# A change to a kernel

A Trainium2 kernel in raw Bass. Each change is traced through the code before it is run; then its result is given, and at the end why.

## The inputs

From the reference program:

~~~python
kernel_name = 'mk_flamingo_gated_d1_seqx_r8_a998d9'
~~~

The reference program's inputs, by name, type and shape:

~~~text
x: float32 [4, 256, 256]
ctx_1024: float32 [4, 256, 128]
g_xattn: float32 [1]
g_ffn: float32 [1]
L0_xattn_in_proj_w: float32 [256, 128]
L0_xattn_conv_w: float32 [256, 4]
L0_xattn_conv_b: float32 [256]
L0_xattn_x_proj_w: float32 [40, 256]
L0_xattn_dt_proj_w: float32 [256, 8]
L0_xattn_dt_proj_b: float32 [256]
L0_xattn_A_log: float32 [256, 16]
L0_xattn_D: float32 [256]
L0_ffn_gate_w: float32 [256, 8]
L0_ffn_w0: float32 [8, 256, 512]
L0_ffn_w1: float32 [8, 256, 512]
L0_ffn_wo: float32 [8, 512, 256]
L0_ffn_decoder_segment_ids: int32 [4, 256]
L0_ffn_decoder_positions: int32 [4, 256]
~~~

## The kernel

This version passes the check below. Parts that the changes do not touch are left out, as marked.

~~~python
from contextlib import ExitStack
import numpy as np
import concourse.bass as bass
from concourse import mybir
F32 = mybir.dt.float32
F32R = mybir.dt.float32r
I32 = mybir.dt.int32
U32 = mybir.dt.uint32
ALU = mybir.AluOpType
ACT = mybir.ActivationFunctionType
AX_X = mybir.AxisListType.X
P = 128
B, L, DX = 4, 256, 256
DM, DI, DS, DC, DR = 128, 256, 16, 4, 8
E, MH, TOPK = 8, 512, 2
TOK = B * L
NBLK = TOK // P
NQ = 2
QB = B // NQ
QT = QB * L
QBLK = QT // P
NT = NQ * DS * 2
SLOTS = (TOK * TOPK - E) // P + E
EPS = 1e-5
GATE_AT = (34, 35)
SUM_AT, DELTA_AT, DU_AT = ((11, 13, 15), (17, 18, 19)), (20, 24), (22, 29)
TURN_X_AT, X_OUT_AT, BASE_AT, BASE_OUT_AT = (25, 25, 46, 54), (30, 30, 51, 59), (31, 60, 61), 36
ADD_X_AT, ADD_GZ_AT, X2_OUT_AT = (37, 38), (39, 40), (44, 45)
ROUTER_AT, LOGITS_AT, STATS_AT, MEAN_AT = (47, 48), 53, (46, 47, 48, 49, 51), 57
# ... lines 30 to 45 stand in the diff
    stack = ExitStack()
    with stack:
        def sb(name, shape, dt=F32):
            return stack.enter_context(nc.sbuf_tensor(name, shape, dt))
        def sem(name):
            return stack.enter_context(nc.semaphore(name))
        at_W = -(-nc.sbuf_base // 32) * 32
        W0 = sb("W0", [P, E, 2, MH])
        W1 = sb("W1", [P, E, 2, MH])
        WO = sb("WO", [P, E, 4, DX])
        at_W0_hi = nc.sbuf_base
# ... lines 57 to 65 left out
        sp_relu, sp_ln, sp_rest = ([early_part(QT) for h in range(2)] for _ in range(3))
        flat = lambda t: t.rearrange("p a b -> p (a b)")
        for terms, buf in ((sp_relu, flat(ctx_sb)), (sp_ln, tapw.rearrange("p h k d -> p (h k d)")), (sp_rest, flat(ctxT))):
            terms += [buf[:, h * QT:(h + 1) * QT] for h in range(2)]
# ... lines 70 to 72 left out
        at_W1_hi = nc.sbuf_base
        free_W1 = sb("free_W1", [P, 6, 2, MH])
        BC = sb("BC", [P, NQ, QT], F32R)
        xT = sb("xT", [P, 2, QT])
        assert at_W1_hi - at_W0_hi == nc.sbuf_base - at_W1_hi == E * 2 * MH * 4
        in_WO = lambda n: WO[:, 2 * n:2 * n + 2, :, :]
        delta_sb, du_sb = (in_WO(n).rearrange("p e k n -> p (e k n)").rearrange("p (q h t) -> p q h t", q=NQ, h=2) for n in (0, 1))
        zs = in_WO(2).rearrange("p e k n -> p (e k n)").rearrange("p (t d) -> p t d", t=NBLK)
        C_rep = in_WO(3).rearrange("p e k n -> p (e k n)").rearrange("p (r t) -> p r t", r=C_RING)
        sel = sb("sel", [P, 2 * DS], F32R)
        at_dA = nc.sbuf_base
# ... lines 84 to 91 stand in the diff
        at_xs = nc.sbuf_base
# ... lines 93 to 98 stand in the diff
        before = sb("before", [P, P])
        Aneg = sb("Aneg", [P, 2, DS])
        xprojT = sb("xprojT", [P, 2, BC_LO + 2 * DS])
        dtw_sb = sb("dtw_sb", [P, 2, DR])
        dtwT = sb("dtwT", [DR, 2, P])
        convw = sb("convw", [P, 2, DC])
        cols = sb("cols", [P, 3, 2])
# ... lines 106 to 116 left out
        lg = sb("lg", [P, QT])
        xproj_sb = lg[0:DR + 2 * DS, 0:DX]
        diag_D = lg[:, DX:2 * DX].rearrange("p (h e) -> p h e", h=2)
# ... lines 120 to 126 left out
        result_id = sb("result_id", [P, NQ, TOPK, QBLK])
        iota_row = sb("iota_row", [P, P])
        spare_id = sb("spare_id", [P, 1])
        hot = sb("hot", [P, NQ, TOPK, QBLK, E])
# ... lines 131 to 140 left out
        iota_c = sb("iota_c", [P, 1, COLS])
        slot_f = sb("slot_f", [P, SLOTS])
        slot_tab = sb("slot_tab", [P, SLOTS], I32)
        picked = sb("picked", [P, NQ, TOPK, QBLK, E])
        rank_f = sb("rank_f", [P, NQ, TOPK, QBLK])
        rank_i = sb("rank_i", [P, NQ, TOPK, QBLK], U32)
        row_i = sb("row_i", [P, NQ, TOPK, QBLK], U32)
        tile_i = sb("tile_i", [P, NQ, TOPK, QBLK], U32)
        spare = sb("spare", [P, COLS])
        y_at = sb("y_at", [P, COLS], U32)
        x_at = sb("x_at", [P, COLS], U32)
        gap = sb("gap", [P, NBLK])
        egap = sb("egap", [P, NBLK])
        eden = sb("eden", [P, NBLK])
        wts = sb("wts", [P, NQ, TOPK, QBLK])
        w_at = sb("w_at", [P, COLS])
        sp_exp = [dA[:, h, :] for h in range(2)] + [tapwT[:, h, :, :].rearrange("p k e -> p (k e)") for h in range(2)]
        delta, du = ([t[:, q, h, :] for q in range(NQ) for h in range(2)] for t in (delta_sb, du_sb))
# ... lines 159 to 169 stand in the diff
        WO_hi, WO_lo = ([overlay(f"{n}{i}", [P, 4, DX], at + b * 4 * DX * 4) for i, at in enumerate((at_u, at_xs))]
                        for n, b in (("WO_hi", 0), ("WO_lo", 1)))
        xT_hi, xT_lo = ([t[:, i, :, :] for i in range(2)] for t in (xT_hi_t, xT_lo_t))
        W0_hi, W1_hi = overlay("W0_hi", [P, E, 2, MH], at_W0_hi), overlay("W1_hi", [P, E, 2, MH], at_W1_hi)
        W0_lo, W1_lo = overlay("W0_lo", [P, E, 2, MH], at_W), overlay("W1_lo", [P, E, 2, MH], at_W + E * 2 * MH * 4)
        y_tile = [lg[:, i * DX:(i + 1) * DX] for i in range(2)]
        dt_w = xT[:, 0, :].rearrange("p (h e) -> p h e", h=2)
        PD = [stack.enter_context(nc.psum_tensor(f"PD{i}", [P, 512], F32)) for i in range(2)]
        PU = [stack.enter_context(nc.psum_tensor(f"PU{i}", [P, 512], F32)) for i in range(2)]
        PY = stack.enter_context(nc.psum_tensor("PY", [P, 2, QT], F32))
        PZ = [stack.enter_context(nc.psum_tensor(f"PZ{i}", [P, 512], F32)) for i in range(2)]
        bank = [PD[0][:, :], PD[1][:, :], PU[0][:, :], PU[1][:, :], PY[:, 0, :], PY[:, 1, :], PZ[0][:, :], PZ[1][:, :]]
        xprojT_ps = [bank[3][:, h * 64:h * 64 + DR + 2 * DS] for h in range(2)]
# ... lines 183 to 189 left out
        XD = [bank[i][0:BC_LO + 2 * DS, :] for i in (4, 7)]
        DEC, BCR = bank[0:2], bank[2:4]
# ... lines 192 to 194 left out
        x_rows = nc.dram_tensor("x_rows", [TOK, DX], F32, kind="Internal").ap()
        ld = {n: sem("ld_" + n) for n in ("ctx", "inw", "convw", "small", "cols", "gate", "A", "x0", "x1", "gates", "w0", "w1", "wo")}
        consts = sem("consts")
        tapw_ok, ctxT_ps, ctxT_ok, ctxT_act, tapT_ps, tapT_ok = map(sem, ("tapw_ok", "ctxT_ps", "ctxT_ok", "ctxT_act", "tapT_ps", "tapT_ok"))
        smallT_ps, small_ok, Aexp_ok, Aneg_ok, sel_ok = map(sem, ("smallT_ps", "small_ok", "Aexp_ok", "Aneg_ok", "sel_ok"))
        tanh_ok, stats_ok, ln_var, rstd_ok, nmr_ok, zs_ok = map(sem, ("tanh_ok", "stats_ok", "ln_var", "rstd_ok", "nmr_ok", "zs_ok"))
        inwT_ps_ok, inwT_ok, xi_ps = map(sem, ("inwT_ps_ok", "inwT_ok", "xi_ps"))
        taps_ok = {(q, h): sem(f"taps_ok{q}{h}") for q, h in ((0, 0), (1, 0), (1, 1))}
        conv_ps, u_ok, xd_ps, dt_ok, bc_hi, bc_lo, draw_ps, abs_ok, relu_ok, sp_exp_ok, sp_ln_ok, one_plus, rest_ok = map(
            sem, ("conv_ps", "u_ok", "xd_ps", "dt_ok", "bc_hi", "bc_lo", "draw_ps", "abs_ok", "relu_ok", "sp_exp_ok", "sp_ln_ok",
                  "one_plus", "rest_ok"))
        delta_ok, du_ok = sem("delta_ok"), sem("du_ok")
# ... lines 207 to 212 stand in the diff
            sem, ("x_stored", "row_hot_ok", "slot_id_ok", "table_ps", "y_at_ok", "x_at_ok"))
        x2_ok, stats2_ok, ln_var2, rstd2_ok, nmr2_ok, xn_ok, logit_ps = map(
            sem, ("x2_ok", "stats2_ok", "ln_var2", "rstd2_ok", "nmr2_ok", "xn_ok", "logit_ps"))
        gc_ok, xT_turned, xT_kept, base_ps, base_kept = map(
            sem, ("gc_ok", "xT_turned", "xT_kept", "base_ps", "base_kept"))
        route, mask_ok, rank_ps, egap_ok, slots_ok = map(
            sem, ("route", "mask_ok", "rank_ps", "egap_ok", "slots_ok"))
        W_hi_ok, W_lo_pool, W_lo_dve, xT_split = map(sem, ("W_hi_ok", "W_lo_pool", "W_lo_dve", "xT_split"))
        x2_dve, last_hc, mask_sum, count_ps = map(sem, ("x2_dve", "last_hc", "mask_sum", "count_ps"))
        w_hi_ok, w_lo_ok = sem("w_hi_ok"), sem("w_lo_ok")
        gap_ok = sem("gap_ok")
        nmr2_pool, mean_neg = sem("nmr2_pool"), sem("mean_neg")
        neg_ok = sem("neg_ok")
        eps_ok = sem("eps_ok")
        dtwT_ok, dt_w_made, dt_w_ok, first_tap, base_ok = map(sem, ("dtwT_ok", "dt_w_made", "dt_w_ok", "first_tap", "base_ok"))
        base_pool, relu_act = sem("base_pool"), sem("relu_act")
        x_in = [sem("x_in0"), sem("x_in1")]
        xT_ps, xT_ok, g_ps, u_ps, silu_ok, hid_ok, hidT_ps, hidT_ok, hidT_split, WO_ok, WO_split, y_ps, y_sb = map(
            sem, ("xT_ps", "xT_ok", "g_ps", "u_ps", "silu_ok", "hid_ok", "hidT_ps", "hidT_ok", "hidT_split", "WO_ok", "WO_split",
                  "y_ps", "y_sb"))
        y_out = [sem("y_out0"), sem("y_out1")]
# ... lines 234 to 239 stand in the diff
        def hi_part(i):
            w, e, k = SPLITS[i]
            return (W0_hi, W1_hi)[w][:, e, k, :]
        def lo_part(i):
            w, e, k = SPLITS[i]
            return (W0_lo, W1_lo)[w][:, e, k, :]
        @block.sync
        def _(sp):
            sp.dma_start(ctx_sb.rearrange("p (b r) d -> p b r d", r=2), ctx_1024.rearrange("b (p r) d -> p b r d", p=P)).then_inc(ld["ctx"], 16)
            sp.dma_start(inw, in_proj_w.rearrange("(p h) d -> p h d", p=P)).then_inc(ld["inw"], 16)
            for q in range(NQ):
                sp.dma_start(xs[:, q * QBLK:(q + 1) * QBLK, :].rearrange("p (b r) d -> p b r d", r=2),
                             x[q * QB:(q + 1) * QB].rearrange("b (p r) d -> p b r d", p=P)).then_inc(ld[f"x{q}"], 16)
            sp.dma_start(gate_sb[:, :, :], gate_w.rearrange("(p k) e -> p k e", p=P)).then_inc(ld["gate"], 16)
            sp.dma_start(Aneg[:, :, :], A_log.rearrange("(p h) n -> p h n", p=P)).then_inc(ld["A"], 16)
            for i, gv in enumerate((g_xattn, g_ffn)):
                sp.dma_start(gates[:, i:i + 1], gv.rearrange("(a n) -> a n", a=1).to_broadcast((P, 1))).then_inc(ld["gates"], 16)
            sp.wait_ge(ld["small"], 16 * 2)
            sp.wait_ge(ld["cols"], 16 * 3)
            sp.wait_ge(ld["gate"], 16)
            sp.wait_ge(ld["x1"], 16)
            for e in range(E):
                sp.dma_start(W1[:, e, :, :], w1[e].rearrange("(k p) m -> p k m", p=P)).then_inc(ld["w1"], 16)
            for e in range(E):
                sp.dma_start(W0[:, e, :, :], w0[e].rearrange("(k p) m -> p k m", p=P)).then_inc(ld["w0"], 16)
            def store_rows(q):
                sp.wait_ge(xn_ok, QBLK * (q + 1))
                sp.dma_start(x_rows[q * QT:(q + 1) * QT, :].rearrange("(b p r) d -> p b r d", p=P, r=2),
                             xn[:, q * QBLK:(q + 1) * QBLK, :].rearrange("p (b r) d -> p b r d", r=2)).then_inc(x_stored, 16)
            def store_pair(b):
                sp.wait_ge(xn_ok, 2 * b + 2)
                sp.dma_start(x_rows[b * L:(b + 1) * L, :].rearrange("(p r) d -> p r d", r=2), xn[:, 2 * b:2 * b + 2, :]).then_inc(x_stored, 16)
            def store_x2(q):
                sp.wait_ge(x2_ok, QB + q)
                if q:
                    sp.wait_ge(x2_dve, 1)
                sp.dma_start(out[q * QT:(q + 1) * QT, :].rearrange("(b p r) d -> p b r d", p=P, r=2),
                             xs[:, q * QBLK:(q + 1) * QBLK, :].rearrange("p (b r) d -> p b r d", r=2)).then_inc(stored, 16)
            def load_WO(n):
                for e in range(2 * n, 2 * n + 2):
                    sp.dma_start(WO[:, e, :, :], wo[e].rearrange("(k p) n -> p k n", p=P)).then_inc(ld["wo"], 16)
# ... lines 281 to 287 stand in the diff
            load_WO(3)
            store_rows(0)
            sp.wait_ge(x2_ps, NQ * QB)
            load_WO(2)
            store_pair(2)
            store_pair(3)
            store_x2(1)
            for i in range(2):
                sp.wait_ge(y_out[i], 16 * ((SLOTS + 1 - i) // 2))
        @block.gpsimd
        def _(pool):
            pool.memset(ident[:, :], 0.0).then_inc(consts, 1)
            pool.wait_ge(consts, 1)
            pool.affine_select(out=ident[:, :], in_=ident[:, :], compare_op=ALU.not_equal, fill=1.0, base=0,
# ... lines 302 to 304 left out
            pool.tensor_tensor(sel[:, :], ident[:, BC_HI:BC_HI + 2 * DS], ident[:, BC_LO:BC_LO + 2 * DS], ALU.add).then_inc(sel_ok, 1)
# ... lines 306 to 312 left out
            for tab, pattern in ((iota_e, [[0, QBLK], [1, E]]), (iota_c, [[0, 1], [1, COLS]]), (iota_k, [[0, E], [P, NBLK]]),
# ... lines 314 to 318 left out
            for q in range(NQ):
                pool.iota(result_id[:, q, :, :].rearrange("p k (b r) -> p k b r", r=2), pattern=[[0, TOPK], [L, QB], [1, 2]], base=q * QT + 1,
# ... lines 321 to 332 left out
            for h in range(2):
                pool.tensor_scalar(diag_D[:, h, :], ident[:, :], cols[:, 2, h:h + 1], None, ALU.mult).then_inc(diag_ok, 1)
            pool.wait_ge(relu_act, 1)
            pool.wait_ge(rest_ok, 2)
            pool.tensor_tensor(sp_relu[1], sp_relu[1], sp_rest[1], ALU.subtract).then_inc(base_pool, 1)
            def drive_input(c):
                pool.wait_ge(delta_copied, c - 1)
                pool.wait_ge(u_ok, 2 * NQ)
                pool.tensor_tensor(du[c], delta[c], u[:, c // 2, c % 2, :], ALU.mult).then_inc(du_pool, 1)
# ... lines 342 to 357 stand in the diff
                        pool.wait_ge(mean_neg, 1)
                        pool.tensor_scalar(nmr[:, 0:QBLK], nmr[:, 0:QBLK], -1.0, None, ALU.mult).then_inc(nmr2_pool, 1)
            times_C(0, DU_AT[0])
            drive_input(2)
            times_C(DU_AT[0], DU_AT[1])
            drive_input(3)
            times_C(DU_AT[1], NT - 1)
            pool.wait_ge(x_stored, 16 * (NQ + 1))
            pool.wait_ge(x_at_ok, 1)
            def x_gather(s):
                if s >= 2:
                    pool.wait_ge(xT_ps, s - 1)
                pool.indirect_dma_start(out=x_tile[s % 2], out_offset=None, in_=x_rows,
                                        in_offset=bass.IndirectOffsetOnAxis(ap=x_at[:, s:s + 1], axis=0)).then_inc(x_in[s % 2], 16)
            for s in range(4):
                x_gather(s)
            pool.wait_ge(stored, 16 * NQ)
            pool.wait_ge(y_at_ok, 1)
# ... lines 376 to 381 stand in the diff
                pool.indirect_dma_start(out=out, out_offset=bass.IndirectOffsetOnAxis(ap=y_at[:, s:s + 1], axis=0),
                                        in_=y_tile[s % 2], in_offset=None, compute_op=ALU.add).then_inc(y_out[s % 2], 16)
        @block.scalar
        def _(act):
            act.dma_start(convw[:, :, :], conv_w.rearrange("(p h) k -> p h k", p=P)).then_inc(ld["convw"], 16)
            act.dma_start(xproj_sb[:, :], x_proj_w).then_inc(ld["small"], 16)
            act.dma_start(dtw_sb[:, :, :], dt_proj_w.rearrange("(p h) r -> p h r", p=P)).then_inc(ld["small"], 16)
# ... lines 389 to 392 left out
            act.activation(inwT, inwT_ps, ACT.Copy).then_inc(inwT_ok, 1)
            act.wait_ge(ctxT_ps, 2 * QB * NQ)
            act.wait_ge(ctxT_ok, 1)
            act.activation(ctxT[:, QB:, DC - 1:].rearrange("p b (l r) -> p b r l", r=2),
                           bank[5].rearrange("p (b r l) -> p b r l", b=QB, r=2), ACT.Copy).then_inc(ctxT_act, 1)
            act.wait_ge(tapT_ps, 1)
            act.activation(tapwT[:, 1, :, :].rearrange("p k e -> p (k e)"), bank[7], ACT.Copy).then_inc(tapT_ok, 1)
            act.wait_ge(ld["convw"], 16)
            def start_taps(q, h):
                act.wait_ge(xi_ps, 2 * q + h - (1 if q else 0) + 1)
                act.activation(u[:, q, h, :], XI[q, h], ACT.Copy, scale=convw[:, h, DC - 1:DC]).then_inc(first_tap, 1)
# ... lines 404 to 411 left out
            act.activation(dtwT[:, :, :].rearrange("r h e -> r (h e)"), bank[3][0:DR, P:3 * P], ACT.Copy).then_inc(dtwT_ok, 1)
# ... lines 413 to 419 left out
            act.activation(dt_w.rearrange("p h e -> p (h e)"), dt_w_ps, ACT.Copy).then_inc(dt_w_ok, 1)
            for h in range(2):
                src = xprojT_ps[h][:, DR:DR + 2 * DS].rearrange("p (o n) -> p o n", o=1).to_broadcast((P, 2, 2 * DS))
                act.activation(xprojT[:, h, BC_HI:].rearrange("p (r n) -> p r n", r=2), src, ACT.Copy).then_inc(small_ok, 1)
# ... lines 424 to 428 left out
            def x2_out(b):
                act.wait_ge(x2_ps, b + 1)
                act.activation(xs[:, 2 * b:2 * b + 2, :].rearrange("p t d -> p (t d)"), PZ[b % QB][:, :], ACT.Copy).then_inc(x2_ok, 1)
            def delta_out(c):
                act.wait_ge(delta_ps, c - 1)
                act.activation(delta[c], DRAW[c], ACT.Copy).then_inc(delta_copied, 1)
            def x_out(q, k):
# ... lines 436 to 438 left out
                act.activation(xT[:, k, :], PZ[k][:, :], ACT.Copy).then_inc(xT_kept, 1)
            def base_out(q):
                act.wait_ge(base_ps, q + 1)
                act.activation(base[:, q * QBLK:(q + 1) * QBLK, :].rearrange("p t e -> p (t e)"), PZ[0][:, 0:QBLK * E], ACT.Copy).then_inc(base_kept, 1)
            def upper(i):
                act.activation(hi_part(i), whole_part(i), ACT.Copy).then_inc(W_hi_ok, 1)
# ... lines 445 to 485 left out
            def rows_hi(q):
                act.wait_ge(xd_ps, q + 1)
                act.wait_ge(consts, 3)
                act.activation(BC[0:BC_LO + 2 * DS, q, :], XD[q], ACT.Copy).then_inc(bc_hi, 1)
            def spread_C(pair):
                act.wait_ge(c_ps, pair + 1)
# ... lines 492 to 497 stand in the diff
                    for i in range(2 * NQ):
                        if n == X_OUT_AT[i]:
                            x_out(i // 2, i % 2)
                    if n == BASE_OUT_AT:
                        base_out(0)
                    if n in DELTA_AT:
                        delta_out(2 + DELTA_AT.index(n))
                    if n == ROOT_AT:
                        root(0)
                    if n in X2_OUT_AT:
                        x2_out(X2_OUT_AT.index(n))
                    if n in SPLIT_AT:
                        if n == SPLIT_AT[0]:
                            act.wait_ge(ld["w1"], 16 * E)
                        if SPLITS[SPLIT_AT.index(n)] == (0, 0, 0):
                            act.wait_ge(ld["w0"], 16 * E)
                            act.wait_ge(delta_copied, 2)
                            act.wait_ge(one_plus, 2 * NQ)
# ... lines 516 to 521 stand in the diff
                    if n >= 2:
                        act.wait_ge(scan_done, n - 1)
                    act.activation(DEC[n % 2].rearrange("p (b l) -> p b l", b=QB)[:, :, 1:L],
                                   delta[2 * q + h].rearrange("p (b l) -> p b l", b=QB)[:, :, 1:L],
                                   ACT.Exp, scale=Aneg[:, h, pair % DS:pair % DS + 1]).then_inc(exp_done, 1)
                    if n == 0:
                        spread_C(0)
            def root(q):
                cut = slice(q * QBLK, (q + 1) * QBLK)
# ... lines 531 to 568 left out
            decay(16, NT)
            base_out(1)
            act.wait_ge(exp_done, NT)
# ... lines 572 to 575 left out
            act.wait_ge(b_ps, NT // 2)
            act.wait_ge(c_ps, NT // 2)
            normed(range(QBLK))
            for i in range(EARLY + len(UPPER_AT), EARLY + 9):
                upper(i)
            x2_out(3)
            for i in range(EARLY + 9, len(SPLITS)):
# ... lines 583 to 591 left out
            def xT_out(s, i):
                act.wait_ge(xT_ps, s + 1)
                if not (isinstance(s, int) and s < 2):
                    act.wait_ge(u_ps, s - 1)
                act.activation(xT_hi[i].rearrange("p k t -> p (k t)"), bank[6][:, i * DX:(i + 1) * DX], ACT.Copy).then_inc(xT_ok, 1)
            def silu(s, i):
                act.wait_ge(g_ps, s + 1)
                if not (isinstance(s, int) and s < 2):
                    act.wait_ge(hidT_ps, s - 1)
                act.activation(hid[:, i, :], bank[i][:, :], ACT.Silu).then_inc(silu_ok, 1)
            def hidT_out(s, i):
                act.wait_ge(hidT_ps, s + 1)
                if not (isinstance(s, int) and s < 1):
                    act.wait_ge(y_ps, s)
                act.activation(hidT_hi[:, :, :].rearrange("p k t -> p (k t)"), bank[4 + i], ACT.Copy).then_inc(hidT_ok, 1)
            def WO_out(s, i):
                expert = act.value_load(slot_tab[0:1, bass.ds(s, 1)], min_val=0, max_val=E - 1)
                if not (isinstance(s, int) and s < 2):
                    act.wait_ge(y_ps, s - 1)
                for h in range(2):
                    cut = slice(2 * h, 2 * h + 2)
                    act.activation(WO_hi[i][:, cut, :].rearrange("p k n -> p (k n)"),
                                   WO[:, bass.ds(expert, 1), cut, :].rearrange("p o k n -> p (o k n)"), ACT.Copy).then_inc(WO_ok, 1)
            def y_out_of_bank(s, i, reused):
# ... lines 616 to 618 left out
                act.activation(y_tile[i], bank[7][:, i * DX:(i + 1) * DX], ACT.Copy,
                               scale=w_at[:, bass.ds(s, 1)]).then_inc(y_sb, 1)
            def expert_tile(s, i, reused):
                hidT_out(s, i)
                if not (isinstance(s, int) and s + 2 >= SLOTS):
                    xT_out(s + 2, i)
                if not (isinstance(s, int) and s < 1):
                    y_out_of_bank(s - 1, 1 - i, reused)
                if not (isinstance(s, int) and s + 1 >= SLOTS):
# ... lines 628 to 646 left out
        def _(pe):
            pe.wait_ge(consts, 2)
            for _ in range(8):
                pe.matmul(bank[3][:, 0:P], ident[:, :], ident[:, :], start=True, stop=True)
            pe.wait_ge(ld["ctx"], 16)
            for t in range(NBLK):
                pe.transpose(bank[4 + t // 4][:, (t % 4) * P:(t % 4 + 1) * P], ctx_sb[:, t, :], ident[:, :]).then_inc(ctxT_ps, 1)
            pe.wait_ge(ld["inw"], 16)
            for h in range(2):
                mm = pe.transpose(inwT_ps[:, h * P:(h + 1) * P], inw[:, h, :], ident[:, :])
            mm.then_inc(inwT_ps_ok, 1)
            pe.wait_ge(tapw_ok, DC)
            for k in range(DC):
                mm = pe.transpose(bank[7][:, k * P:(k + 1) * P], tapw[:, 1, k, :], ident[:, :])
# ... lines 661 to 670 left out
            for h in range(2):
                pe.transpose(dtwT_ps[h], dtw_sb[:, h, :], ident[:, :])
            for h in range(2):
                mm = pe.transpose(xprojT_ps[h], xproj_sb[:, :].rearrange("k (e h) -> k h e", h=2)[:, h, :], ident[0:DR + 2 * DS, 0:DR + 2 * DS])
# ... lines 675 to 703 left out
            mm.then_inc(smallT_ps, 1)
            x_dbl(0)
            delta_raw(1)
            def spread_B(pair):
                pe.wait_ge(bc_lo, pair // DS + 1)
                if pair:
                    pe.wait_ge(c_ok, pair)
# ... lines 711 to 718 stand in the diff
                if m == 0:
                    if q:
                        pe.wait_ge(gz_ok, h + 1)
                    pe.wait_ge(diag_ok, 2)
                    pe.matmul(PY[:, h, :], diag_D[:, h, :], u[:, q, h, :], start=True, stop=False)
                if n == NT - 1:
# ... lines 725 to 731 stand in the diff
                    if ahead < NT // 2 and n % 2 == 0:
                        spread_C(ahead)
                    sum_states(n)
                    if ahead + 1 < NT // 2 and n % 2 == 0:
                        spread_B(ahead + 1)
            def delta_sum(c, part):
                pe.wait_ge(rest_ok, c + 1)
                pe.wait_ge(neg_ok, 2)
                if part == 0:
                    pe.matmul(DRAW[c], ident[:, :], sp_relu[c], start=True, stop=False)
                elif part == 1:
                    pe.matmul(DRAW[c], neg_id[:, :], sp_rest[c], start=False, stop=False)
                else:
                    pe.wait_ge(sp_ln_ok, c + 1)
                    pe.matmul(DRAW[c], ident[:, :], sp_ln[c], start=False, stop=True).then_inc(delta_ps, 1)
            def turn_x(q, k):
# ... lines 748 to 753 left out
                for r in range(QBLK):
                    mm = pe.transpose(PZ[k][:, r * P:(r + 1) * P], x_cols[:, q * QBLK + r, k, :], ident[:, :])
# ... lines 756 to 763 left out
            def add_x(q, r):
# ... lines 765 to 768 left out
                for l in range(2):
                    pe.matmul(PZ[r][:, l * DX:(l + 1) * DX], ident[:, :], xs[:, q * QBLK + 2 * r + l, :], start=(l == 0), stop=False)
# ... lines 771 to 845 left out
            through(ADD_NEXT_AT + 1, NT)
# ... lines 847 to 849 left out
            def gated_rows(r, h):
                pe.wait_ge(gz_ok, 2 + h + 1)
                x2 = PZ[r][:, :].rearrange("p (l e h) -> p l h e", l=2, h=2)
                for l in range(2):
                    mm = pe.matmul(x2[:, l, h, :], z_cols[:, QBLK + 2 * r + h, l, :], scaled_id[:, :],
                                   start=(r == 0), stop=(r == 0 or (h == 1 and l == 1)))
                if h:
# ... lines 857 to 863 stand in the diff
            pe.wait_ge(base_kept, 2)
            gated_rows(0, 0)
            router(1, 1)
            gated_rows(1, 0)
            gated_rows(0, 1)
            gated_rows(1, 1)
            fill("mask", TABLE)
# ... lines 871 to 874 left out
            n = NQ * TOPK * QBLK
            for j in range(n):
# ... lines 877 to 880 left out
                mm = pe.matmul(TABLE[:, 0:COLS], row_hot[:, j, :], slot_id[:, j, :], start=(j == 0), stop=(j == n - 1))
# ... lines 882 to 884 left out
            for j in range(n):
                if j and j % 4 == 0:
                    fill("table", PD[1][:, :])
                mm = pe.matmul(bank[5][:, 0:2 * COLS].rearrange("p (i s) -> p i s", i=2), row_hot[:, j, :], slot_w[:, :, j, :], start=(j == 0), stop=(j == n - 1))
            mm.then_inc(w_at_ps, 1)
            def x_turn(s, i, loaded):
                pe.wait_ge(x_in[i], loaded)
                if not (isinstance(s, int) and s < 1):
                    pe.wait_ge(xT_split, s)
                for k in range(2):
                    mm = pe.transpose(bank[6][:, i * DX + k * P:i * DX + (k + 1) * P], x_tile[i][:, k * P:(k + 1) * P], ident[:, :])
# ... lines 896 to 904 left out
            def gate(s, i, expert):
                pe.wait_ge(xT_ok, s + 1)
                if not (isinstance(s, int) and s < 2):
                    pe.wait_ge(silu_ok, s - 1)
                if isinstance(s, int) and s in GATE_LOW:
                    pe.wait_ge(W_lo_dve, GATE_LOW[s])
                product(W0_hi, W0_lo, bank[0:2], i, expert, g_ps, split=s + 1)
            def up(s, i, expert):
                if not (isinstance(s, int) and s < 2):
# ... lines 914 to 919 stand in the diff
                if isinstance(s, int) and s < 2:
                    pe.wait_ge(w_at_ok, 2)
                else:
                    pe.wait_ge(hidT_split, s - 1)
                for k in range(4):
                    mm = pe.transpose(bank[4 + i][:, k * P:(k + 1) * P], hid[:, i, k * P:(k + 1) * P], ident[:, :])
                mm.then_inc(hidT_ps, 1)
            def down(s, i):
                pe.wait_ge(hidT_ok, s + 1)
                pe.wait_ge(WO_ok, 2 * s + 2)
                if not (isinstance(s, int) and s < 1):
                    pe.wait_ge(y_sb, s)
                for n, (x, w) in enumerate(((hidT_hi, WO_hi[i]), (hidT_hi, WO_lo[i]), (hidT_lo, WO_hi[i]))):
# ... lines 933 to 936 left out
                    for k in range(4):
                        mm = pe.matmul(bank[7][:, i * DX:(i + 1) * DX], x[:, k, :], w[:, k, :],
# ... lines 939 to 947 left out
                hid_turn(s, i)
                if nxt:
                    gate(s + 1, 1 - i, follows)
                    up(s + 1, 1 - i, follows)
                down(s, i)
            x_turn(0, 0, 16)
# ... lines 954 to 960 stand in the diff
            up(0, 0, first)
            second = expert_of(1)
            x_turn(2, 0, 32)
            gate(1, 1, second)
            hid_turn(0, 0)
            up(1, 1, second)
# ... lines 967 to 980 left out
        def _(dve):
# ... lines 982 to 984 left out
            for k in range(DC):
                dve.tensor_scalar(tapw[:, 1, k, :], inw[:, 1, :], convw[:, 1, k:k + 1], None, ALU.mult).then_inc(tapw_ok, 1)
# ... lines 987 to 1001 left out
            def first_mean(q):
                cut = slice(q * QBLK, (q + 1) * QBLK)
                dve.wait_ge(rstd_ok, q + 1)
                dve.scalar_tensor_tensor(out=nmr[:, cut], in0=mv[:, 0, cut, 0], scalar=-1.0, in1=rstd[:, 0, cut],
                                         op0=ALU.mult, op1=ALU.mult).then_inc(nmr_ok, 1)
            def taps(q, h):
# ... lines 1008 to 1010 left out
                for back in range(1, DC):
                    if back > 1:
                        dve.wait_ge(taps_ok[q, h], back - 1)
                    dve.scalar_tensor_tensor(out=q_u[:, :, back:], in0=xi[:, :, 0:L - back], scalar=convw[:, h, DC - 1 - back:DC - back],
                                             in1=q_u[:, :, back:], op0=ALU.mult, op1=ALU.add).then_inc(taps_ok[q, h], 1)
# ... lines 1016 to 1020 left out
            def centred_gate():
                dve.wait_ge(smallT_ps, 2)
                dve.wait_ge(consts, 2)
                dve.scalar_tensor_tensor(out=gc[:, :, :], in0=gate_sum.rearrange("p (o e) -> p o e", o=1).to_broadcast((P, 2, E)), scalar=-1.0 / DX,
                                         in1=gate_sb[:, :, :], op0=ALU.mult, op1=ALU.add).then_inc(gc_ok, 1)
                dve.wait_ge(gc_ok, 1)
                dve.wait_ge(tanh_ok, 1)
                dve.tensor_scalar(gc_gz[:, :, :], gc[:, :, :], tg[:, 0:1], None, ALU.mult).then_inc(gc_ok, 1)
                dve.tensor_scalar(scaled_id[:, :], ident[:, :], tg[:, 0:1], None, ALU.mult).then_inc(gc_ok, 1)
            def rows_lo(q):
                dve.wait_ge(bc_hi, q + 1)
                rows = slice(BC_LO, BC_LO + 2 * DS)
                dve.tensor_tensor(BC[rows, q, :], XD[q][rows, :], BC[rows, q, :], ALU.subtract).then_inc(bc_lo, 1)
            def magnitude(c):
                dve.wait_ge(relu_ok, c + 1)
                dve.scalar_tensor_tensor(out=sp_exp[c], in0=sp_relu[c], scalar=-2.0, in1=DRAW[c], op0=ALU.mult, op1=ALU.add).then_inc(abs_ok, 1)
# ... lines 1037 to 1054 left out
            def drive_input(c):
                dve.wait_ge(delta_ok, c + 1)
                dve.tensor_tensor(du[c], delta[c], u[:, c // 2, c % 2, :], ALU.mult).then_inc(du_ok, 1)
# ... lines 1058 to 1067 left out
            rows_lo(0)
            dve.wait_ge(Aexp_ok, 1)
            dve.tensor_scalar(Aneg[:, :, :], Aneg[:, :, :], -1.0, None, ALU.mult).then_inc(Aneg_ok, 1)
            drive_input(0)
            rounding(1)
            def drive(n):
                q, pair, h = n // (2 * DS), n // 2, n % 2
# ... lines 1075 to 1090 stand in the diff
                it = 2 * q + h
                dve.wait_ge(y_done, NT // NQ * q + 2 * DS - 1 + h)
                dve.wait_ge(zs_ok, QBLK * q + QB * (h + 1) if q else QBLK)
                if it:
                    dve.wait_ge(gz_ok, it)
                zh = zs[:, :, :].rearrange("p (r h) l -> p h r l", h=2)[:, h, 2 * q:2 * q + 2, :]
                dve.tensor_tensor(zh, PY[:, h, :].rearrange("p (r l) -> p r l", r=QB), zh, ALU.mult).then_inc(gz_ok, 1)
# ... lines 1098 to 1115 left out
            def normed(q):
                cut = slice(q * QBLK, (q + 1) * QBLK)
                dve.wait_ge(rstd2_ok, NQ)
                dve.scalar_tensor_tensor(out=nmr[:, cut], in0=mv[:, 1, cut, 0], scalar=-1.0, in1=rstd[:, 1, cut],
                                         op0=ALU.mult, op1=ALU.mult).then_inc(nmr2_ok, 1)
# ... lines 1121 to 1148 left out
            def chosen_two(found):
                which = iota_e[:, :, :].rearrange("p (o t) e -> p o t e", o=1).to_broadcast((P, NQ, QBLK, E))
                need(found)
                for k in range(TOPK):
# ... lines 1153 to 1156 left out
                dve.tensor_tensor_scan(upto[:, :, :].rearrange("p e t -> p (e t)"), carry[:, :, :].rearrange("p e t -> p (e t)"),
                                       mask[:, :, :].rearrange("p e t -> p (e t)"), 0.0, ALU.mult, ALU.add).then_inc(mask_sum, 1)
            def lower(parts):
                for i in parts:
                    dve.wait_ge(W_hi_ok, i + 1)
                    dve.tensor_tensor(lo_part(i), whole_part(i), hi_part(i), ALU.subtract).then_inc(W_lo_dve, 1)
# ... lines 1163 to 1167 left out
            def places():
                n = NQ * TOPK * QBLK
# ... lines 1170 to 1178 left out
                ends = mark(dve.tensor_tensor_scan(tile_end[:, :], ones[:, 0:E], tiles[:, :], 0.0, ALU.mult, ALU.add))
# ... lines 1180 to 1186 left out
                placed = mark(dve.scalar_tensor_tensor(out=rank[:, :, :].rearrange("p t e -> p e t"), in0=first_slot[:, :].rearrange("p (e o) -> p e o", o=1).to_broadcast((P, E, NBLK)),
                                                       scalar=float(P), in1=RANKS[:, 0:E * NBLK].rearrange("p (e t) -> p e t", e=E), op0=ALU.mult, op1=ALU.add))
# ... lines 1189 to 1191 left out
                for k in range(TOPK):
                    chosen = mark(dve.tensor_tensor(picked[:, :, k, :, :].rearrange("p q t e -> p q (t e)"), hot[:, :, k, :, :].rearrange("p q t e -> p q (t e)"), at_all, ALU.mult))
# ... lines 1194 to 1202 left out
                wide = lambda t: t.rearrange("p (n o) -> p n o", o=1).to_broadcast((P, n, COLS))
                dve.tensor_tensor(slot_w[:, 0, :, :], iota_c[:, :, :].to_broadcast((P, n, COLS)), wide(tile_i[:, :, :, :].rearrange("p q k t -> p (q k t)")), ALU.is_equal).then_inc(slot_hot_ok, 1)
                normed(1)
                dve.wait_ge(rstd2_ok, NQ)
                dve.tensor_tensor(gap[:, :], gap[:, :], rstd[:, 1, :], ALU.mult).then_inc(gap_ok, 1)
                rows_hot(0)
                dve.wait_ge(slot_hot_ok, 1)
                dve.tensor_tensor(slot_id[:, :, :], slot_w[:, 0, :, :].bitcast(F32), wide(result_id[:, :, :, :].rearrange("p q k t -> p (q k t)")), ALU.mult).then_inc(slot_id_ok, 1)
# ... lines 1211 to 1229 left out
            for i in range(QBLK):
                through(at, STATS_AT[i])
                row_stat(i)
                at = STATS_AT[i]
            through(at, STATS_AT[QBLK])
            variance(0)
            through(STATS_AT[QBLK], LOGITS_AT)
# ... lines 1237 to 1245 stand in the diff
            logits_of(1)
            chosen_two(best_two(1))
            link(dve.tensor_tensor(gap[:, :], top[:, :, 1], top[:, :, 0], ALU.subtract))
            residual()
            row_stats(1, 0)
            places()
            dve.wait_ge(egap_ok, 1)
# ... lines 1253 to 1255 left out
            link(dve.tensor_scalar(wts[:, :, 0, :], by_q(eden), tg[:, 1:2], None, ALU.mult))
            link(dve.tensor_tensor(wts[:, :, 1, :], wts[:, :, 0, :], by_q(egap), ALU.mult))
            dve.wait_ge(table_ps, 1)
            dve.tensor_scalar(x_at[:, :], TABLE[:, 0:COLS], -1.0, 0.0, ALU.add, ALU.max).then_inc(x_at_ok, 1)
# ... lines 1260 to 1263 left out
            wide_w = lambda t: t[:, :].bitcast(F32).rearrange("p (n o) -> p n o", o=1).to_broadcast((P, NQ * TOPK * QBLK, COLS))
            hot_w = slot_w[:, 0, :, :].bitcast(F32)
            dve.wait_ge(w_lo_ok, 1)
            dve.tensor_tensor(slot_w[:, 1, :, :], hot_w, wide_w(w_lo), ALU.mult).then_inc(slot_w_ok, 1)
            dve.wait_ge(slot_w_ok, 1)
            dve.tensor_tensor(slot_w[:, 0, :, :], hot_w, wide_w(w_hi), ALU.mult).then_inc(slot_w_ok, 1)
# ... lines 1270 to 1272 left out
            empty = mark(dve.tensor_scalar(spare[:, :], TABLE[:, 0:COLS], 0.0, spare_id[:, 0:1], ALU.is_equal, ALU.mult))
# ... lines 1274 to 1277 left out
            dve.scalar_tensor_tensor(out=y_at[:, :], in0=TABLE[:, 0:COLS], scalar=-1.0, in1=spare[:, :],
                                     op0=ALU.add, op1=ALU.add).then_inc(y_at_ok, 1)
            def split_x(s, i):
                dve.wait_ge(xT_ok, s + 1)
                dve.tensor_tensor(xT_lo[i].rearrange("p k t -> p (k t)"), bank[6][:, i * DX:(i + 1) * DX],
                                  xT_hi[i].rearrange("p k t -> p (k t)"), ALU.subtract).then_inc(xT_split, 1)
            def hidden(s, i):
                dve.wait_ge(silu_ok, s + 1)
                dve.wait_ge(u_ps, s + 1)
                dve.tensor_tensor(hid[:, i, :], bank[2 + i][:, :], hid[:, i, :], ALU.mult).then_inc(hid_ok, 1)
# ... lines 1288 to 1295 left out
                    dve.wait_ge(WO_ok, 2 * s + h + 1)
                    dve.tensor_tensor(WO_lo[i][:, cut, :].rearrange("p k n -> p (k n)"),
                                      WO[:, bass.ds(expert, 1), cut, :].rearrange("p o k n -> p (o k n)"),
                                      WO_hi[i][:, cut, :].rearrange("p k n -> p (k n)"), ALU.subtract).then_inc(WO_split, 1)
            split_x(0, 0)
            dve.wait_ge(w_at_ps, 1)
            dve.tensor_copy(w_at[:, :], bank[5][:, 0:COLS]).then_inc(w_at_ok, 1)
# ... lines 1303 to 1315 stand in the diff
                    s = 2 * t + i
                    split_WO(s, i)
                    split_hidT(s, i)
                    split_x(s + 2, i)
                    hidden(s + 1, 1 - i)
            for s in range(SLOTS - 3, SLOTS):
                split_WO(s, s % 2)
# ... lines 1323 to 1330 left out
def kernel(**inputs):
# ... lines 1332 to 1339 left out
    out = nc.dram_tensor("out", (TOK + P, DX), F32, kind="ExternalOutput").ap()
    build(nc, *args, out)
    result = run_bass_kernel_spmd(nc, [arrays], core_ids=[0])
    return result.results[0]["out"][:TOK].reshape(B, L, DX)
~~~

## The check

Each version is built for the chip and then run in the instruction-level simulator with its race detector on. The run must end, and the outputs must be finite and agree with the reference within bounds. A version can fail by a data race, a semaphore race, a deadlock, NaN or inf, wrong values, a read of memory that it has not written, or a refusal by the build. The simulator fills memory that was never written with NaN and refuses most reads of bytes that still belong to an earlier tile.

## Change 1, to the kernel above

~~~diff
--- before.py
+++ after.py
@@ -30,16 +30,20 @@
 ADD_NEXT_AT = 62
 RAW_AT, LOW_AT, ROOT_AT = 4, 3, 54
 UNROLL = 6
-SPLITS = tuple((w, e, k) for w, experts in ((1, range(6)), (0, range(E)), (1, range(6, E))) for e in experts for k in range(2))
+SPLITS = tuple((w, e, k) for w, experts in ((1, range(3)), (0, range(3)), (1, range(3, 6)), (0, range(3, E)), (1, range(6, E)))
+               for e in experts for k in range(2))
 SPLIT_AT = (3, 6, 9, 12, 15, 18, 24, 26, 31, 33, 36, 39, 41, 44, 47, 49, 52, 54)
 EARLY = len(SPLIT_AT)
 UPPER_AT = (50, 53, 56, 57, 59, 60, 62)
-LATE = tuple(range(EARLY, EARLY + 8)) + (28, 29, 26, 27, 30, 31)
-GATE_LOW, UP_LOW = {3: 2, 4: 4, 5: 6, 6: 8, 7: 12}, {6: 10, 7: 14}
+LOWER_AT = (4, 9, 12, 15, 21, 24, 26, 34, 37, 40, 46, 49)
+LATE_DVE, LATE_POOL = (18, 19, 12, 13, 20, 21, 14, 15, 22, 23, 24, 25, 26, 27), (16, 17, 28, 29, 30, 31)
+GATE_LOW, UP_LOW = {3: 2, 4: 6, 5: 10, 6: 12, 7: 14}, {3: 4, 4: 8}
+UP_LOW_POOL = {5: 2, 6: 4, 7: 6}
+POOL_PAIRS = (5, 11, 17, 23, 28)
 FILL = {"gated": 3, "mask": 3, "places": 17, "rows": 1, "weights": 6, "table": 1, "turn": 3}
 COLS = SLOTS + SLOTS % 2
 BC_HI, BC_LO = 32, 64
-RING = 4
+RING = 6
 C_RING = 4
 def build(nc, x, ctx_1024, g_xattn, g_ffn, in_proj_w, conv_w, conv_b, x_proj_w, dt_proj_w, dt_proj_b,
           A_log, D, gate_w, w0, w1, wo, out):
@@ -84,8 +88,7 @@
         dA = sb("dA", [P, 2, QT])
         at_states = nc.sbuf_base
         states = sb("states", [P, RING, QT])
-        at_hC = nc.sbuf_base
-        hC = sb("hC", [P, 2, QT])
+        at_x = at_states + 4 * QT * 4
         at_u = nc.sbuf_base
         u = sb("u", [P, NQ, 2, QT])
         xn = u[:, :, :, :].rearrange("p q h t -> p (q h t)").rearrange("p (t d) -> p t d", t=NBLK)
@@ -93,6 +96,7 @@
         xs = sb("xs", [P, NBLK, DX])
         x_cols = xs[:, :, :].rearrange("p t (d k) -> p t k d", k=2)
         z_cols = zs.rearrange("p t (l r) -> p t r l", r=2)
+        B_rep = sb("B_rep", [P, QT])
         ident = sb("ident", [P, P])
         ones = sb("ones", [P, P])
         scaled_id = sb("scaled_id", [P, P])
@@ -159,11 +163,11 @@
         hid = dA
         def overlay(name, shape, offset):
             return nc.alloc_sbuf_tensor_at(name, shape, F32R, offset=offset)
-        x_tile = [hC[:, 0, i * DX:(i + 1) * DX] for i in range(2)]
+        x_tile = [states[:, 4, i * DX:(i + 1) * DX] for i in range(2)]
         row_hot = overlay("row_hot", [P, NQ * TOPK * QBLK, P], at_states)
         slot_w = overlay("slot_w", [P, 2, NQ * TOPK * QBLK, COLS], at_dA)
         w_hi, w_lo = (overlay(name, [P, NQ * TOPK * QBLK], at_dA + (6 + i) * 512) for i, name in enumerate(("w_hi", "w_lo")))
-        slot_id = overlay("slot_id", [P, NQ * TOPK * QBLK, COLS], at_hC + 2 * DX * 4)
+        slot_id = overlay("slot_id", [P, NQ * TOPK * QBLK, COLS], at_x + 2 * DX * 4)
         xT_hi_t = overlay("xT_hi", [P, 2, 2, P], at_states + QT * 4)
         xT_lo_t = overlay("xT_lo", [P, 2, 2, P], at_states)
         hidT_hi, hidT_lo = (overlay(n, [P, 4, P], at_states + b * QT * 4) for n, b in (("hidT_hi", 2), ("hidT_lo", 3)))
@@ -207,6 +211,7 @@
         delta_ps, delta_copied, du_pool = map(sem, ("delta_ps", "delta_copied", "du_pool"))
         dec_clear, b_ps, c_ps, c_ok = sem("dec_clear"), sem("b_ps"), sem("c_ps"), sem("c_ok")
         diag_ok, gz_ok, x2_ps, logits_ok = sem("diag_ok"), sem("gz_ok"), sem("x2_ps"), sem("logits_ok")
+        b_copied, dbu_pool = sem("b_copied"), sem("dbu_pool")
         exp_done, dbu_done, scan_done, hc_done, y_done = map(sem, ("exp_done", "dbu_done", "scan_done", "hc_done", "y_done"))
         row_i_ok = sem("row_i_ok")
         x_stored, row_hot_ok, slot_id_ok, table_ps, y_at_ok, x_at_ok = map(
@@ -234,6 +239,8 @@
         slot_hot_ok, wts_ok, slot_w_ok, w_at_ps, w_at_ok = map(sem, ("slot_hot_ok", "wts_ok", "slot_w_ok", "w_at_ps", "w_at_ok"))
         stored = sem("stored")
         block = stack.enter_context(nc.Block())
+        def by_dve(pairs):
+            return 2 * sum(p not in POOL_PAIRS for p in range(pairs))
         def whole_part(i):
             w, e, k = SPLITS[i]
             return (W0, W1)[w][:, e, k, :]
@@ -281,7 +288,8 @@
             store_x2(0)
             sp.wait_ge(hc_done, NT - 1)
             sp.wait_ge(exp_done, NT)
-            sp.wait_ge(dbu_done, NT)
+            sp.wait_ge(dbu_done, by_dve(NT // 2))
+            sp.wait_ge(dbu_pool, 2 * len(POOL_PAIRS))
             load_WO(0)
             load_WO(1)
             sp.wait_ge(last_hc, 1)
@@ -342,16 +350,22 @@
             def lower(i):
                 pool.wait_ge(W_hi_ok, i + 1)
                 pool.tensor_tensor(lo_part(i), whole_part(i), hi_part(i), ALU.subtract).then_inc(W_lo_pool, 1)
+            def times_B(n):
+                q, pair, h = n // (2 * DS), n // 2, n % 2
+                pool.wait_ge(b_copied, POOL_PAIRS.index(pair) + 1)
+                pool.wait_ge(du_pool if q else du_ok, h + 1)
+                pool.wait_ge(y_done, n - RING + 1)
+                pool.tensor_tensor(states[:, n % RING, :], B_rep[:, :], du[2 * q + h], ALU.mult).then_inc(dbu_pool, 1)
             def times_C(at, end):
                 for n in range(at, end):
                     pair = n // 2
                     pool.wait_ge(c_ok, pair + 1)
                     pool.wait_ge(scan_done, n + 1)
-                    if n >= 2:
-                        pool.wait_ge(y_done, n - 1)
-                    pool.tensor_tensor(hC[:, n % 2, :], states[:, n % RING, :], C_rep[:, pair % C_RING, :], ALU.mult).then_inc(hc_done, 1)
-                    if n in SPLIT_AT:
-                        lower(SPLIT_AT.index(n))
+                    pool.tensor_tensor(states[:, n % RING, :], states[:, n % RING, :], C_rep[:, pair % C_RING, :], ALU.mult).then_inc(hc_done, 1)
+                    if (n + 4) // 2 in POOL_PAIRS:
+                        times_B(n + 4)
+                    if n in LOWER_AT:
+                        lower(LOWER_AT.index(n))
                     if n == MEAN_AT:
                         pool.wait_ge(rstd2_ok, 1)
                         pool.tensor_tensor(nmr[:, 0:QBLK], mv[:, 1, 0:QBLK, 0], rstd[:, 1, 0:QBLK], ALU.mult).then_inc(mean_neg, 1)
@@ -376,6 +390,8 @@
             for s in range(SLOTS):
                 if s + 4 < SLOTS:
                     x_gather(s + 4)
+                if s < len(LATE_POOL):
+                    lower(LATE_POOL[s])
                 if s:
                     pool.wait_ge(y_out[1 - s % 2], 16 * ((s + 1) // 2))
                 pool.wait_ge(y_sb, s + 1)
@@ -492,6 +508,11 @@
                 if pair >= C_RING:
                     act.wait_ge(hc_done, 2 * (pair - C_RING + 1))
                 act.activation(C_rep[:, pair % C_RING, :], BCR[(pair + 1) % 2], ACT.Copy).then_inc(c_ok, 1)
+            def copy_B(pair):
+                act.wait_ge(b_ps, pair + 1)
+                if POOL_PAIRS.index(pair):
+                    act.wait_ge(dbu_pool, 2 * POOL_PAIRS.index(pair))
+                act.activation(B_rep[:, :], BCR[pair % 2], ACT.Copy).then_inc(b_copied, 1)
             def decay(at, end):
                 for n in range(at, end):
                     q, pair, h = n // (2 * DS), n // 2, n % 2
@@ -516,6 +537,8 @@
                         upper(SPLIT_AT.index(n))
                     if n in UPPER_AT:
                         upper(EARLY + UPPER_AT.index(n))
+                    if h == 0 and pair + 1 in POOL_PAIRS:
+                        copy_B(pair + 1)
                     if h == 0 and pair:
                         spread_C(pair)
                     act.wait_ge(delta_copied if q else delta_ok, h + 1)
@@ -711,8 +734,10 @@
                 pe.matmul(BCR[pair % 2], sel[:, pair % DS:pair % DS + 1].to_broadcast((P, P)), BC[:, pair // DS, :], start=True, stop=True).then_inc(b_ps, 1)
             def spread_C(pair):
                 pe.wait_ge(bc_lo, pair // DS + 1)
-                if pair:
-                    pe.wait_ge(dbu_done, 2 * pair)
+                if pair - 1 in POOL_PAIRS:
+                    pe.wait_ge(b_copied, POOL_PAIRS.index(pair - 1) + 1)
+                elif pair:
+                    pe.wait_ge(dbu_done, by_dve(pair))
                 pe.matmul(BCR[(pair + 1) % 2], sel[:, DS + pair % DS:DS + pair % DS + 1].to_broadcast((P, P)), BC[:, pair // DS, :], start=True, stop=True).then_inc(c_ps, 1)
             def sum_states(n):
                 q, m, h = n // (2 * DS), n // 2 % DS, n % 2
@@ -725,7 +750,7 @@
                     pe.wait_ge(last_hc, 1)
                 else:
                     pe.wait_ge(hc_done, n + 1)
-                pe.matmul(PY[:, h, :], ident[:, :], hC[:, n % 2, :], start=False, stop=(m == DS - 1)).then_inc(y_done, 1)
+                pe.matmul(PY[:, h, :], ident[:, :], states[:, n % RING, :], start=False, stop=(m == DS - 1)).then_inc(y_done, 1)
             def through(at, end):
                 for n in range(at, end):
                     ahead = n // 2 + 2
@@ -857,7 +882,7 @@
                     mm.then_inc(x2_ps, 1)
             pe.wait_ge(scan_done, NT)
             pe.wait_ge(W_hi_ok, 1)
-            pe.wait_ge(dbu_done, NT)
+            pe.wait_ge(dbu_done, by_dve(NT // 2))
             pe.wait_ge(c_ok, NT // 2)
             fill("gated", TABLE)
             router(1, 0)
@@ -914,6 +939,8 @@
                     pe.wait_ge(hid_ok, s - 1)
                 if isinstance(s, int) and s in UP_LOW:
                     pe.wait_ge(W_lo_dve, UP_LOW[s])
+                if isinstance(s, int) and s in UP_LOW_POOL:
+                    pe.wait_ge(W_lo_pool, len(LOWER_AT) + UP_LOW_POOL[s])
                 product(W1_hi, W1_lo, bank[2:4], i, expert, u_ps)
             def hid_turn(s, i):
                 pe.wait_ge(hid_ok, s + 1)
@@ -954,7 +981,7 @@
             fill("turn", PD[1][:, :])
             pe.wait_ge(slots_ok, 1)
             first = expert_of(0)
-            pe.wait_ge(W_lo_pool, EARLY)
+            pe.wait_ge(W_lo_pool, len(LOWER_AT))
             pe.wait_ge(W_hi_ok, len(SPLITS))
             gate(0, 0, first)
             x_turn(1, 1, 16)
@@ -1075,16 +1102,20 @@
                 dve.wait_ge(b_ps, pair + 1)
                 dve.wait_ge(du_pool if q else du_ok, h + 1)
                 if n >= RING:
-                    dve.wait_ge(hc_done, n - RING + 1)
+                    dve.wait_ge(y_done, n - RING + 1)
                 dve.tensor_tensor(states[:, n % RING, :], BCR[pair % 2], du[2 * q + h], ALU.mult).then_inc(dbu_done, 1)
             def scan(n):
+                pair = n // 2
                 dve.wait_ge(exp_done, n + 1)
-                dve.wait_ge(dbu_done, n + 1)
+                if pair in POOL_PAIRS:
+                    dve.wait_ge(dbu_pool, 2 * POOL_PAIRS.index(pair) + n % 2 + 1)
+                else:
+                    dve.wait_ge(dbu_done, by_dve(pair) + n % 2 + 1)
                 dve.tensor_tensor_scan(states[:, n % RING, :], DEC[n % 2], states[:, n % RING, :], 0.0,
                                        ALU.mult, ALU.add).then_inc(scan_done, 1)
             def through(at, end):
                 for n in range(at, end):
-                    if n + 1 < NT:
+                    if n + 1 < NT and (n + 1) // 2 not in POOL_PAIRS:
                         drive(n + 1)
                     scan(n)
             def gated(q, h):
@@ -1237,9 +1268,8 @@
             logits_of(0)
             through(LOGITS_AT, NT)
             dve.wait_ge(c_ok, NT // 2)
-            dve.wait_ge(y_done, NT - 2)
             dve.wait_ge(scan_done, NT)
-            dve.tensor_tensor(hC[:, 1, :], states[:, (NT - 1) % RING, :], C_rep[:, (NT // 2 - 1) % C_RING, :], ALU.mult).then_inc(last_hc, 1)
+            dve.tensor_tensor(states[:, (NT - 1) % RING, :], states[:, (NT - 1) % RING, :], C_rep[:, (NT // 2 - 1) % C_RING, :], ALU.mult).then_inc(last_hc, 1)
             best_two(0)
             gated(1, 0)
             gated(1, 1)
@@ -1303,13 +1333,13 @@
             dve.wait_ge(w_at_ok, 1)
             dve.tensor_tensor(w_at[:, :], w_at[:, :], bank[5][:, COLS:2 * COLS], ALU.add).then_inc(w_at_ok, 1)
             split_x(1, 1)
-            lower(LATE[:2])
+            lower(LATE_DVE[:2])
             hidden(0, 0)
             for s in range(6):
                 split_WO(s, s % 2)
                 split_hidT(s, s % 2)
                 split_x(s + 2, s % 2)
-                lower(LATE[2 * s + 2:2 * s + 4])
+                lower(LATE_DVE[2 * s + 2:2 * s + 4])
                 hidden(s + 1, (s + 1) % 2)
             with dve.Fori(3, (SLOTS - 3) // 2) as t:
                 for i in range(2):
~~~

### Trace

1. The hunks in order.
 - Constants: `SPLITS` reordered, `LOWER_AT`, `LATE_DVE`/`LATE_POOL`, new low-part tables, `POOL_PAIRS = (5, 11, 17, 23, 28)`, `RING` 4 to 6.
 - SBUF: `hC` removed, `at_x` added, `B_rep` added (2048 bytes); `x_tile` and `slot_id` moved to the end of `states`.
 - Semaphores `b_copied`, `dbu_pool`; helper `by_dve`.
 - sync: the wait before `load_WO(0)` split in two.
 - gpsimd: `times_B`, in-place `times_C`, `LOWER_AT`, late lowers in the scatter loop.
 - scalar: `copy_B` and its call in `decay`.
 - tensor: `spread_C` waits, `sum_states` operand, `by_dve`, `UP_LOW_POOL`, the `W_lo_pool` count.
 - vector: `drive`, `scan`, `through`, the last C product, `LATE_DVE`.

2. Layout. `states` now has 6 slots of 2048 bytes, 12288 in all, which equals the old 4 slots plus the 2 of `hC`. `at_x = at_states + 4 * QT * 4` is the old start of `hC`. `x_tile` takes 2*256 floats, all of slot 4. `slot_id` takes 16*24 = 384 floats in slot 5, and `row_hot` takes 16*128 floats, slots 0 to 3. The overlays therefore keep their old bytes. Only `B_rep` adds space, 2 KiB. Several allocation lines are left out, so a total cannot be formed.

3. Does the new `SPLITS` order still match the expert counts? Indices 0-5 are W1 experts 0-2, 6-11 are W0 experts 0-2, 12-17 are W1 experts 3-5, 18-27 are W0 experts 3-7, and 28-31 are W1 experts 6-7. Pool lowers 0-11 first, and `pe.wait_ge(W_lo_pool, len(LOWER_AT))` covers experts 0-2. `LATE_DVE` in pairs is W0e3, W1e3, W0e4, W1e4, W0e5, W0e6, W0e7. This agrees with `GATE_LOW` 2, 6, 10, 12, 14 and with `UP_LOW` 4, 8. `LATE_POOL` is W1e5, e6, e7, which agrees with 2, 4, 6. The tables close.

4. Index 6, (0,0,0), is now split at n = 24 after `act.wait_ge(delta_copied, 2)`. `DELTA_AT = (20, 24)`, and `delta_out(3)` stands earlier in the same trip, so the scalar engine has issued both increments by then. That wait is met. Pool's `lower(6)` comes at n = 26, after `upper(6)` at 24, and the other pairs (4 after 3, 9 after 6, 49 after 39) also follow their upper part.

5. Ring reuse. `drive(n)` waits for `y_done` n - 5, meaning the matmul of n - 6 has read the slot. `times_C` overwrites the slot in place after `scan_done` n + 1, and `sum_states` reads it after `hc_done` n + 1. The scan starts from 0.0 and does not need the preceding slot. At n = 6 `times_B(10)` waits for `y_done` 5, the matmul of n = 4 on the same slot 4. No access in this chain is unordered.

6. `by_dve` counts. Before pair 6 there are five DVE pairs, so `by_dve(6)` is 10, and `scan(12)` waits for `dbu_done` 11, which `drive(12)` supplies. For pair 5, `scan(10)` and `scan(11)` wait for `dbu_pool` 1 and 2. The ten pool products meet `2 * len(POOL_PAIRS)`. The counts close.

7. The new copy of B. The scalar code in `decay` reads:
 `if h == 0 and pair + 1 in POOL_PAIRS: copy_B(pair + 1)`
 `if h == 0 and pair: spread_C(pair)`
 On the trip n = 8, h = 0 and pair = 4, so `copy_B(5)` is issued ahead of `spread_C(4)`. `copy_B(5)` begins with `act.wait_ge(b_ps, 6)`. Question: can the sixth `b_ps` come before the scalar engine does `spread_C(4)`?

8. The sixth `b_ps` belongs to `spread_B(5)` on the tensor engine. The loop `through` sets `ahead = n // 2 + 2` and calls `spread_B(ahead + 1)` on even n, so n = 0 issues pair 3, n = 2 pair 4 and n = 4 pair 5. `spread_B` carries `if pair: pe.wait_ge(c_ok, pair)`, so pair 5 needs `c_ok` at 5. The need is real: B of pair 5 goes to `BCR[5 % 2]`, bank `BCR[1]`, and C of pair 4 sits in `BCR[(4 + 1) % 2]`, the same bank.

9. Who raises `c_ok`? The printed increment is in the scalar `spread_C`, `act.activation(C_rep[...], BCR[(pair + 1) % 2], ACT.Copy).then_inc(c_ok, 1)`, once a pair. `spread_C(0)` runs at n = 0, and pairs 1, 2, 3 at n = 2, 4, 6. On reaching n = 8 the value is 4, and the fifth increment is `spread_C(4)`, placed behind `copy_B(5)`. The final waits for `c_ok` at `NT // 2` = 32 agree with one increment for each of 32 pairs.

10. Could the scalar engine go past the waiting `copy_B(5)`? The Trainium skill's PSUM page gives ScalarE's queue as strict FIFO, and the wait precedes the copy in that engine's own program. So ACT at n = 8 waits for `b_ps` 6, PE at n = 4 waits for `c_ok` 5, and `c_ok` 5 comes from an ACT instruction behind the first wait. Neither wait depends on data or speed.

11. Could an earlier wait stop the run elsewhere first? ACT needs `scan_done` 6 for n = 7. `scan(5)` needs `drive(5)`, which has no ring wait because 5 < `RING`, and B of pair 2, issued ahead of the loop since the loop starts at pair 3. Pool's `lower(0)` at n = 4 needs `W_hi_ok` 1, given by ACT at n = 3. PE at n = 4 calls `spread_C(4)`, waiting for `dbu_done` 8 from `drive(7)`; that needs `y_done` 2 and B of pair 3, issued at n = 0. `spread_B(4)` at PE n = 2 needs `c_ok` 4, from ACT at n = 6, whose `c_ps` 4 is C of pair 3, issued earlier in PE's n = 2 trip. The pipeline does reach the cycle.

12. The other pool pairs have the same shape: `copy_B(11)` at n = 20 waits for B of pair 11, which needs `c_ok` 11, and `spread_C(10)` stands behind it. Pool would also stop at `times_B(10)` for want of `b_copied` 1, and PE later in `spread_C(6)`, but both only follow from the first block.

13. Weighing. The expert tables, ring reuse and counts close, and the space total stays open but grows by only 2 KiB. The ACT-to-PE cycle at the first pool pair is certain on every schedule and comes early, before any late-phase code runs. The forecast is a deadlock, with ACT held at `b_ps` 6 and PE at `c_ok` 5.

Verdict before the run: it deadlocks (chance of passing: 3 in 100).

### Result

The version deadlocked.

~~~text
DeadlockException: Deadlock detected!
simulate(): machine quiescent with 12 timeline(s) still parked — deadlock:
  Core 0: PE waits for ACT, ACT waits for PE.
  The program has branches, so an instruction said to be still to come may never run.
  Core 0: PE is stuck at I-1624 (Matmult, kernel.py:734): c_ok (Sem158) is 4 and must be >= 5. ACT I-774 (Activation, kernel.py:510) would add 1, but comes 2 instructions after I-771, where ACT is stuck; 27 more instructions would add to it.
  Core 0: ACT is stuck at I-771 (Activation, kernel.py:515): b_ps (Sem156) is 5 and must be >= 6. PE I-1624 (Matmult, kernel.py:734) would add 1, but PE is stuck at it; 26 more instructions would add to it.
  Core 0: DVE is stuck at I-3666 (EventSemaphore, just before kernel.py:1114): exp_done (Sem165) is 8 and must be >= 9. ACT I-777 (Activation, kernel.py:547) would add 1, but comes 4 instructions after I-771, where ACT is stuck; 55 more instructions would add to it.
  Core 0: PL is stuck at I-190 (EventSemaphore, just before kernel.py:358): b_copied (Sem163) is 0 and must be >= 1. ACT I-771 (Activation, kernel.py:515) would add 1, but ACT is stuck at it; 4 more instructions would add to it.
  Core 0: SP is stuck at I-98 (DMACopy, kernel.py:283): x2_ok (Sem177) is 0 and must be >= 2. ACT I-980 (Activation, kernel.py:447) would add 1, but comes 139 instructions after I-771, where A
~~~

## Trying a fix

Steps 7 to 10 found it: PE at I-1624 is `spread_B(5)`, with `c_ok` 4 of 5; ACT at I-771 is `copy_B(5)`, with `b_ps` 5 of 6. The missing increment, I-774, is `spread_C(4)`, so `spread_C(pair)` must precede `copy_B(pair + 1)`.

~~~diff
--- before.py
+++ after.py
@@ -538,8 +538,8 @@
                     if n in UPPER_AT:
                         upper(EARLY + UPPER_AT.index(n))
+                    if h == 0 and pair:
+                        spread_C(pair)
                     if h == 0 and pair + 1 in POOL_PAIRS:
                         copy_B(pair + 1)
-                    if h == 0 and pair:
-                        spread_C(pair)
                     act.wait_ge(delta_copied if q else delta_ok, h + 1)
                     if n >= 2:
~~~

At n = 8 ACT now raises `c_ok` to 5 first; PE then needs only `hc_done` 5 before `spread_B(5)`, and the scans behind that need exponentials ACT has already issued. The other four pool pairs keep the same distance. No count or space changes. The remaining risk is a second fault in the late phase, such as the earlier W0 splits over left-out early buffers; a pass is likely. Chance of passing: 77 in 100.

The patched version passed the check.

The pass confirms that the ACT–PE cycle is gone and that no second fault lay behind it in the simulator; the patched version was not run on a chip. The swap cures the fault, adds no wait and gives up no part of the change. The forecast's risk over left-out early buffers was a guess.

## Why change 1 failed

The deciding rule comes from the code: C of one pair and B of the next share a `BCR` bank, so C must be copied out before B is written, and any ACT copy of that B must follow. Before the change ACT copied no B out of `BCR`, so `spread_C` stood alone.

A chip should hang too (not run): the waits are in the program.

The trace in hindsight. Steps 7 to 9 decided it and hold; the message prints their values. Step 12 is wrong in one point: PE does not also stop in `spread_C(6)`, since it is held earlier, at `spread_B(5)`, and never gets there. Step 11's finding that the run gets that far is borne out by `exp_done` 8.

Step 11 rested partly on left-out lines: the issue of the first B and C products ahead of PE's loop. Step 2 left the space total open; since the version was built and simulated, the 2 KiB of `B_rep` fit. The failing run does not test the ring reuse of step 5 past the block or the late lower parts of step 3, but the patched version keeps those lines and passed the check.

To carry over. When a change adds a wait to an engine's program, check that the increment it waits for does not itself need, directly or through other engines, an increment placed later in that program; with alternating PSUM banks, that can be an older copy out of the same bank.
